# A change to a kernel

A Trainium2 kernel in raw Bass. Each change is traced through the code before it is run; then its result is given, and at the end why.

## The inputs

The reference program's inputs, by name, type and shape:

~~~text
x: float32 [2, 1024, 256]
ctx_768: float32 [2, 77, 192]
L0_xattn_Wq: float32 [256, 1024]
L0_xattn_Wk: float32 [192, 1024]
L0_xattn_Wv: float32 [192, 1024]
L0_xattn_Wo: float32 [1024, 256]
L0_xattn_bo: float32 [256]
L0_ffn_Ws1: float32 [256, 128]
L0_ffn_Ws2: float32 [128, 256]
L0_ffn_W1: float32 [8, 256, 128]
L0_ffn_W2: float32 [8, 128, 256]
L0_ffn_Wr: float32 [256, 8]
~~~

## The kernel

This version passes the check below. Parts that the changes do not touch are left out, as marked.

~~~python
from contextlib import ExitStack
import concourse.bass as bass
from concourse import mybir
from concourse.alu_op_type import AluOpType as ALU
F32 = mybir.dt.float32
F32R = mybir.dt.float32r
I32 = mybir.dt.int32
ACT = mybir.ActivationFunctionType
X = mybir.AxisListType.X
P = 128
EPS = 1e-5
def live(t, tiles):
    return not isinstance(t, int) or 0 <= t < tiles
def program(nc, x, x_t, ctx_p, wq_t, wk_p, wv_p, wo, bo, ws1, ws2, w1, w2, wr, out):
    B, TQ, D = x.shape
    TK = ctx_p.shape[2] // B
    H = wo.shape[0] // P
    HG = H // 2
    WB = wk_p.shape[2] // P
    E, _, FE = w1.shape
    DCH = D // P
    BK = B * TK
    HK = H * TK
    HALF = H // 2 * TK
    KC = -(-HK // P)
    KLAST = HK - (KC - 1) * P
    TILES = B * TQ // P
    TG = TILES // 4
    NL = FE + E
    SCALE2 = float(P) ** -0.5
    assert B == 2 and FE == P and TILES % 4 == 0 and HALF <= 512 and KC == 5 and DCH == 2
    GATE_STEPS = 9
    WARM_UP = 9
    HALFP = P // 2
    assert WB == HG + 2 and HG == 4
    PB = (KC - 1) * P
    XO = PB
    LO = XO + D
    HO = LO + P
    assert PB == 512 and HO + P == 1024
    with ExitStack() as ctx:
        def sb(name, shape, dt=F32):
            return ctx.enter_context(nc.sbuf_tensor(name, shape, dt))
        def psum(name, shape):
            return ctx.enter_context(nc.psum_tensor(name, shape, F32))
        def sem(name):
            return ctx.enter_context(nc.semaphore(name))
        ctx_sb = sb("ctx_sb", [P, 2, BK])
        wqt_sb = sb("wqt_sb", [P, H, D])
        wq_mean = sb("wq_mean", [P, 2, H])
        wo_sb = sb("wo_sb", [P, H, D])
        kt_sb = sb("kt_sb", [P, H, BK])
        vt_sb = sb("vt_sb", [P, H, BK])
        ut_sb = sb("ut_sb", [P, DCH, B, HK])
        a_hi = sb("a_hi", [P, DCH, B, HK], F32R)
        a_lo = sb("a_lo", [P, DCH, B, HK], F32R)
        u_hi = sb("u_hi", [P, B, KC, D], F32R)
        u_lo = sb("u_lo", [P, B, KC, D], F32R)
        bo_sb = sb("bo_sb", [P, D])
        wsr_sb = sb("wsr_sb", [P, DCH, NL])
        wsr_c = sb("wsr_c", [P, DCH, NL])
        ws2_sb = sb("ws2_sb", [P, D])
        ws2_hi = sb("ws2_hi", [P, D], F32R)
        ws2_lo = sb("ws2_lo", [P, D], F32R)
        ident = sb("ident", [P, P])
        mean_of = sb("mean_of", [P, P])
        pow_neg = sb("pow_neg", [P, 2])
        bn1 = sb("bn1", [P, 2, 6])
        mv1 = sb("mv1", [P, 2, 2])
        var1 = sb("var1", [P, TILES])
        rstd1 = sb("rstd1", [P, TILES])
        pow_pos = sb("pow_pos", [P, TILES])
        x_sb = sb("x_sb", [P, TILES, D])
        xt_sb = sb("xt_sb", [P, DCH, B, TQ])
        xb_sb = sb("xb_sb", [P, 2, D])
        x1_sb = sb("x1_sb", [P, TILES, D])
        assert TILES == 2 * H and H * D == 2 * H * P
        wk_sb = sb("wk_sb", [P, 2, WB, P])
        wv_sb = sb("wv_sb", [P, 2, WB, P])
        y_sb = sb("y_sb", [P, TILES, D])
        xt_hi = sb("xt_hi", [P, 2, DCH, P], F32R)
        xt_lo = sb("xt_lo", [P, 2, DCH, P], F32R)
        probs = sb("probs", [P, 2, KC * P])
        pt_hi = sb("pt_hi", [P, KC * P + P], F32R)
        pt_lo = sb("pt_lo", [P, KC * P + P], F32R)
        g_sb = sb("g_sb", [P, D])
        g_last = sb("g_last", [P, D])
        x1_tr = sb("x1_tr", [P, 2, D])
        h_relu = sb("h_relu", [P, 2, FE])
        h2 = sb("h2", [P, 2, FE])
        bn2 = sb("bn2", [P, 2, 6])
        mv2 = sb("mv2", [P, 2, 2])
        var2 = sb("var2", [P, 2])
        row_max = sb("row_max", [P, 2, H])
        neg_max = sb("neg_max", [P, 2, H])
        sums = sb("sums", [P, 2, H])
        recip = sb("recip", [P, 2, H])
        top8 = sb("top8", [P, 2, 8])
        rvar2 = sb("rvar2", [P, TILES])
        rstd2 = sb("rstd2", [P, TILES])
        logits = sb("logits", [P, TILES, E])
        gap = sb("gap", [P, TILES])
        gap_s = sb("gap_s", [P, TILES])
        gap_e = sb("gap_e", [P, TILES])
        gap_d = sb("gap_d", [P, TILES])
        gate = sb("gate", [P, TILES])
        gate_any = sb("gate_any", [P, 1])
        flag = sb("flag", [1, 1], I32)
        assert E == H and DCH * FE == D
        w1_sb = wqt_sb[:, :, :].rearrange("p e (c f) -> p e c f", c=DCH)
        w2_sb = wo_sb
        gate_e = sb("gate_e", [P, E])
        gate_max = sb("gate_max", [P, 1])
        r_bn = sb("r_bn", [P, 6])
        r_mv = sb("r_mv", [P, 2])
        xt_flat = xt_sb[:, 0, :, :].rearrange("p b n -> p (b n)")
        xn = x_sb[:, 0, :]
        xnt = x_sb[:, 1, :].rearrange("p (c n) -> p c n", c=DCH)
        hr = xt_flat[:, 0:E * P].rearrange("p (e n) -> p e n", e=E)
        s_ps = psum("s_ps", [P, 4, 512])
        g_ps = psum("g_ps", [P, 1024])
        o_ps = psum("o_ps", [P, 512])
        f_ps = psum("f_ps", [P, 512])
        routed_banks = [s_ps[:, 2, :], s_ps[:, 3, :], o_ps[:, :], f_ps[:, :]]
        once_banks = [g_ps[:, 0:512], g_ps[:, 512:1024], o_ps[:, :], f_ps[:, :]]
        a_banks = [s_ps[:, i, :] for i in range(4)] + once_banks
        u_bank = {(0, 0): once_banks[0], (0, 1): once_banks[1], (1, 0): once_banks[2], (1, 1): once_banks[3]}
        last_bank = s_ps[:, 3, :]
        wmean_bank = once_banks[2]
        ctx_in, wsr_in, wo_in, bo_in = (sem(n) for n in ("ctx_in", "wsr_in", "wo_in", "bo_in"))
        wk_in = [sem(f"wk_in{i}") for i in range(2)]
        wv_in = [sem(f"wv_in{i}") for i in range(2)]
        ws2_in = sem("ws2_in")
        wq_in = [sem(f"wq_in{i}") for i in range(2)]
        xt_in = [sem(f"xt_in{i}") for i in range(4)]
        x_in = [sem(f"x_in{i}") for i in range(4)]
        y_out = sem("y_out")
        w12_in = sem("w12_in")
        const_ready = sem("const_ready")
        fill_ready = sem("fill_ready")
        wmean_ready = sem("wmean_ready")
        ws2hi_ready, ws2lo_ready = sem("ws2hi_ready"), sem("ws2lo_ready")
# ... lines 143 to 176 left out
        bn2_done, mv2_done, var2_done, rvar2_done = (sem(n) for n in ("bn2_done", "mv2_done", "var2_done", "rvar2_done"))
        f_ready = sem("f_ready")
        last_ready = sem("last_ready")
        last_logits = sem("last_logits")
        relu_done, h2_ready = sem("relu_done"), sem("h2_ready")
        top_done, logits_done = sem("top_done"), sem("logits_done")
        gap_done = sem("gap_done")
        y_ready = sem("y_ready")
        gs = sem("gs")
        r_x, r_xt, r_xtc, r_h, r_hc, r_y, r_relu, r_acc, r_out, r_dve = (sem(n) for n in ("r_x", "r_xt", "r_xtc", "r_h", "r_hc", "r_y", "r_relu", "r_acc", "r_out", "r_dve"))
        def last_columns(t):
            return P if isinstance(t, int) and t < 2 else 2 * P
        LAST = TILES - 2
        def late(t):
            return isinstance(t, int) and t >= LAST
        def pt_bank(t, par, c):
            return s_ps[:, 2 * par, (c - 2) * P:(c - 1) * P] if late(t) and c >= 2 else g_ps[:, c * P:(c + 1) * P]
        def pt_count(t, pair):
            return LAST + 2 * (t - LAST) + pair + 1 if late(t) else t + 1
        def hidden_units(t):
            return o_ps[:, 0:P] if isinstance(t, int) and t == TILES - 1 else f_ps[:, D:D + FE]
        x_rows = x.rearrange("b (n p) d -> p n b d", p=P)
        out_rows = out.rearrange("b (n p) d -> p n b d", p=P)
        xt_rows = x_t.rearrange("(c p) (b n) -> p c b n", p=P, b=B)
        y_pairs = y_sb[:, :, :].rearrange("p (n b) d -> p n b d", b=B)
        x_pairs = x_sb[:, :, :].rearrange("p (n b) d -> p n b d", b=B)
        NB = TQ // P
        GB = NB // 4
        def pairs(eng, first, last, step):
            with eng.Fori(first // 2, last // 2) as j:
                for par in range(2):
                    step(2 * j + par, par)
        def wait_apart(eng, semaphore, count):
            eng.wait_ge(const_ready, 4)
            eng.wait_ge(semaphore, count)
        block = ctx.enter_context(nc.Block())
        @block.sync
        def _(sp):
            sp.dma_start(ctx_sb[:, :, :], ctx_p).then_inc(ctx_in, 16)
            for i in range(2):
                sp.dma_start(wk_sb[:, i, :, :].rearrange("p e c -> p (e c)"), wk_p[:, i, :]).then_inc(wk_in[i], 16)
            for i in range(2):
                sp.dma_start(wv_sb[:, i, :, :].rearrange("p e c -> p (e c)"), wv_p[:, i, :]).then_inc(wv_in[i], 16)
            for i in range(2):
                sp.dma_start(wqt_sb[:, i * H // 2:(i + 1) * H // 2, :],
                             wq_t.rearrange("(h p) d -> p h d", p=P)[:, i * H // 2:(i + 1) * H // 2, :]).then_inc(wq_in[i], 16)
            def load_x_t(i):
                for c in range(DCH):
                    sp.dma_start(xt_sb[:, c, :, i * GB * P:(i + 1) * GB * P],
                                 xt_rows[:, c, :, i * GB * P:(i + 1) * GB * P]).then_inc(xt_in[i], 16)
            def load_x(i):
                for b in range(B):
                    sp.dma_start(x_pairs[:, i * GB:(i + 1) * GB, b, :], x_rows[:, i * GB:(i + 1) * GB, b, :]).then_inc(x_in[i], 16)
            load_x_t(0)
            load_x(0)
            sp.dma_start(wo_sb[:, :, :], wo.rearrange("(h p) d -> p h d", p=P)).then_inc(wo_in, 16)
            sp.dma_start(wsr_sb[:, :, 0:FE], ws1.rearrange("(c p) f -> p c f", p=P)).then_inc(wsr_in, 16)
            sp.dma_start(wsr_sb[:, :, FE:NL], wr.rearrange("(c p) e -> p c e", p=P)).then_inc(wsr_in, 16)
            sp.dma_start(bo_sb[:, :], bo.rearrange("(a d) -> a d", a=1).broadcast_to([P, D])).then_inc(bo_in, 16)
            sp.dma_start(ws2_sb[:, :], ws2).then_inc(ws2_in, 16)
            for i in range(1, 4):
                load_x_t(i)
                load_x(i)
            def keep_x1(k):
                sp.wait_ge(x1_ready, 2 * k + 2)
                sp.dma_start(x1_sb[:, bass.ds(2 * k, 2), :], x1_tr[:, :, :]).then_inc(x1_kept, 16)
            def store(k):
                sp.wait_ge(y_ready, 2 * k + 2)
                sp.dma_start(out_rows[:, k, :, :], y_sb[:, bass.ds(2 * k, 2), :]).then_inc(y_out, 16)
            keep_x1(0)
            with sp.Fori(1, NB) as k:
                keep_x1(k)
                store(k - 1)
            for b in range(B):
                sp.wait_ge(y_ready, 2 * (NB - 1) + b + 1)
                sp.dma_start(out_rows[:, NB - 1, b, :], y_sb[:, 2 * (NB - 1) + b, :]).then_inc(y_out, 16)
            sp.wait_ge(y_out, 16 * (NB + 1))
            sp.wait_ge(gs, GATE_STEPS)
            any_open = sp.value_load(flag[0:1, 0:1], min_val=0, max_val=1)
            with sp.If(any_open > 0):
                sp.dma_start(w1_sb[:, :, :, :].rearrange("p e c f -> p (e c) f"),
                             w1.rearrange("e (c p) f -> p (e c) f", p=P)).then_inc(w12_in, 16)
                sp.dma_start(w2_sb[:, :, :], w2.rearrange("e p d -> p e d")).then_inc(w12_in, 16)
                with sp.Fori(0, NB) as k:
                    sp.wait_ge(r_acc, 2 * k + 2)
                    sp.dma_start(out_rows[:, k, :, :], y_sb[:, bass.ds(2 * k, 2), :]).then_inc(r_out, 16)
                sp.wait_ge(r_out, 16 * NB)
        @block.tensor
        def _(pe):
            def context_rows(w, w_in, banks, ready):
                for i in range(2):
                    pe.wait_ge(w_in[i], 16)
                    for j in range(HG):
                        h = HG * i + j
                        pe.matmul(banks[h // 2][:, (h % 2) * BK:(h % 2 + 1) * BK], w[:, i, j, :], ctx_sb[:, 0, :],
                                  start=h % 2 == 0, stop=False)
                    for j in range(2):
                        for half in range(2):
                            h = HG * i + 2 * half + j
                            rows = slice(half * HALFP, (half + 1) * HALFP)
                            mm = pe.matmul(banks[h // 2][:, j * BK:(j + 1) * BK], w[rows, i, HG + j, :],
                                           ctx_sb[rows, 1, :], start=False, stop=j == 1)
                            if j == 1:
                                mm.then_inc(ready, 1)
            def make_a():
                for h in range(H):
                    pe.wait_ge(wq_ready, h // (H // 2) + 1)
                    if h < 4:
                        pe.wait_ge(kt_copied, h + 1)
                    else:
                        pe.wait_ge(vt_copied, h - 3)
                    for c in range(DCH):
                        mm = pe.matmul(a_banks[h][:, c * BK:(c + 1) * BK], wqt_sb[:, h, c * P:(c + 1) * P],
                                       kt_sb[:, h, :], start=True, stop=True)
                    mm.then_inc(a_ready, 1)
            def three(out_ap, hi, lo, rhs_hi, rhs_lo, first, last):
                pe.matmul(out_ap, hi, rhs_hi, start=first, stop=False)
                pe.matmul(out_ap, lo, rhs_hi, start=False, stop=False)
                return pe.matmul(out_ap, hi, rhs_lo, start=False, stop=last)
            def make_ut():
                for h in range(H):
                    if h == 0:
                        pe.wait_ge(wo_in, 16)
                        pe.wait_ge(vt_copied, H // 2)
                    pe.wait_ge(alo_ready, H // 2 + h + 1) if h < H // 2 else pe.wait_ge(ut_copied, h - H // 2 + 1)
                    if h == 2:
                        pe.wait_ge(wsr_ready, 1)
                    for c in range(DCH):
                        mm = pe.matmul(once_banks[h % 4][:, c * BK:(c + 1) * BK], wo_sb[:, h, c * P:(c + 1) * P],
                                       vt_sb[:, h, :], start=True, stop=True)
                    mm.then_inc(ut_ready, 1)
            def u_chunk(b, c, to):
                rows = P if c < KC - 1 else KLAST
                for d in range(DCH):
                    mm = pe.transpose(to[0:rows, d * P:(d + 1) * P], ut_sb[:, d, b, c * P:c * P + rows], ident[:, :])
                return mm
            def make_u(b, i):
                pe.wait_ge(ut_copied, H // 2 + 2 * max(b, i) + i + 1)
                for c in (2 * i, 2 * i + 1):
                    mm = u_chunk(b, c, u_bank[b, i][:, (c % 2) * D:(c % 2 + 1) * D])
                mm.then_inc(u_ready[b], 1)
# ... lines 318 to 344 left out
            def transposes_x1(t, par, mm):
                if live(t - 1, TILES):
                    pe.wait_ge(x1_ready, t)
                    for c in range(DCH):
                        mm = pe.transpose(g_ps[:, XO + c * P:XO + (c + 1) * P],
                                          x1_tr[:, 1 - par, c * P:(c + 1) * P], ident[:, :])
                mm.then_inc(g_done, 1)
            def ffn_rows(t):
                pe.wait_ge(ptlo_last, t + 1)
                return three(f_ps[:, 0:D], pt_hi[:, KC * P:], pt_lo[:, KC * P:], ws2_hi[:, :], ws2_lo[:, :], True, True)
            def ffn(t, par):
                pe.wait_ge(g_ready, t)
                if not isinstance(t, int) or t >= 2:
                    pe.wait_ge(logits_done, t - 1)
                if not isinstance(t, int) or t >= 3:
                    pe.wait_ge(y_ready, t - 2)
                for c in range(DCH):
                    mm = pe.matmul(f_ps[:, D:D + NL], g_sb[:, c * P:(c + 1) * P], wsr_c[:, c, :],
                                   start=c == 0, stop=c == DCH - 1)
                if live(t - 2, TILES):
                    mm = ffn_rows(t)
                mm.then_inc(f_ready, 1)
            def attention(t, par):
# ... lines 368 to 371 left out
                for c in range(KC):
# ... lines 373 to 376 left out
                    k = slice(0, P if c < KC - 1 else KLAST)
                    mm = three(o_ps[:, 0:D], pt_hi[k, c * P:(c + 1) * P], pt_lo[k, c * P:(c + 1) * P],
                               u_hi[k, par, c, :], u_lo[k, par, c, :], c == 0, c == KC - 1)
                mm.then_inc(o_ready, 1)
            def step(t, par):
                mm = transposes(t, par)
                if live(t + 2, TILES):
                    if isinstance(t, int) and t == 1:
                        parts = ((1, 0), (1, 1))
                    else:
                        parts = ((0, 0), (0, 1), (1, 0), (1, 1))
                    scores(t + 2, par, parts[:1])
                    transposes_x1(t, par, mm)
                    scores(t + 2, par, parts[1:])
                else:
                    transposes_x1(t, par, mm)
                ffn(t, par)
                attention(t, par)
            pe.wait_ge(fill_ready, 1)
            for _ in range(WARM_UP):
                pe.matmul(f_ps[:, 0:P], mean_of[:, :], mean_of[:, :], start=True, stop=True)
            pe.wait_ge(ctx_in, 16)
            context_rows(wk_sb, wk_in, [s_ps[:, g, :] for g in range(4)], kt_ready)
# ... lines 400 to 404 left out
            for c in range(DCH):
                mm = pe.matmul(wmean_bank[:, 0:NL], mean_of[:, :], wsr_sb[:, c, :], start=c == 0, stop=c == DCH - 1)
            mm.then_inc(wmean_ready, 1)
            scores(0, 0, ((1, 0), (1, 1)))
# ... lines 409 to 420 left out
            scores(3, 1, ((0, 0), (0, 1)))
            pe.wait_ge(ulo_ready[1], 1)
            attention(0, 0)
            pe.wait_ge(ulo_ready[1], 2)
            step(1, 1)
            pe.wait_ge(ws2lo_ready, 1)
            pairs(pe, 2, TILES - 2, step)
            def turned_hidden(to, x1_t):
                for c in range(DCH):
                    mm = pe.matmul(to, wsr_c[:, c, 0:FE], x1_t[:, c * P:(c + 1) * P], start=c == 0, stop=c == DCH - 1)
                mm.then_inc(f_ready, 1)
            def late_logits(t, x1_t):
                for c in range(DCH):
                    mm = pe.matmul(s_ps[:, 2 * (t % 2) + 1, 0:E], x1_t[:, c * P:(c + 1) * P], wsr_c[:, c, FE:NL],
                                   start=c == 0, stop=c == DCH - 1)
                mm.then_inc(last_logits, 1)
            def late_rows(t):
                pe.wait_ge(h2_ready, t + 1)
                pe.matmul(s_ps[:, 2 * (t % 2), 0:D], h2[:, t % 2, :], ws2_sb[:, :], start=True, stop=True).then_inc(last_ready, 1)
            transposes_x1(LAST, 0, transposes(LAST, 0))
            attention(LAST, 0)
            ffn(LAST, 0)
            transposes_x1(LAST + 1, 1, transposes(LAST + 1, 1))
            attention(LAST + 1, 1)
            pe.wait_ge(g_ready, LAST + 1)
            pe.wait_ge(logits_done, LAST)
            pe.wait_ge(y_ready, LAST - 1)
            ffn_rows(LAST + 1)
            turned_hidden(f_ps[:, D:D + P], g_sb)
            transposes_x1(TILES, 0, None)
            late_logits(LAST, g_sb)
            pe.wait_ge(g_ready, TILES)
            turned_hidden(o_ps[:, 0:P], g_last)
            late_rows(LAST)
            late_rows(LAST + 1)
            late_logits(LAST + 1, g_last)
            pe.wait_ge(gs, GATE_STEPS - 2)
            pe.matmul(o_ps[0:1, 0:1], gate_any[:, 0:1], mean_of[:, 0:1], start=True, stop=True).then_inc(gs, 1)
            pe.wait_ge(gs, GATE_STEPS)
            any_open = pe.value_load(flag[0:1, 0:1], min_val=0, max_val=1)
            with pe.If(any_open > 0):
                pe.wait_ge(w12_in, 32)
                with pe.Fori(0, TILES) as t:
                    pe.wait_ge(r_x, t + 1)
                    for c in range(DCH):
                        mm = pe.transpose(g_ps[:, c * P:(c + 1) * P], xn[:, c * P:(c + 1) * P], ident[:, :])
                    mm.then_inc(r_xt, 1)
                    pe.wait_ge(r_xtc, t + 1)
                    for e in range(E):
                        for c in range(DCH):
                            mm = pe.matmul(s_ps[:, e // 4, (e % 4) * P:(e % 4 + 1) * P], w1_sb[:, e, c, :], xnt[:, c, :],
                                           start=c == 0, stop=c == DCH - 1)
                    mm.then_inc(r_h, 1)
                    pe.wait_ge(r_hc, t + 1)
                    for e in range(E):
                        mm = pe.matmul(routed_banks[e // 2][:, (e % 2) * D:(e % 2 + 1) * D], hr[:, e, :], w2_sb[:, e, :],
                                       start=True, stop=True)
                    mm.then_inc(r_y, 1)
        @block.scalar
        def _(act):
            def copy_transposes(t, par):
                if late(t) and t < TILES:
                    for pair in range(2):
                        act.wait_ge(pt_done, pt_count(t, pair))
                        act.activation(pt_hi[:, 2 * pair * P:2 * (pair + 1) * P], (g_ps[:, 0:2 * P], s_ps[:, 2 * par, 0:2 * P])[pair],
                                       ACT.Copy).then_inc(pthi_ready, 1)
                elif live(t, TILES):
                    act.wait_ge(pt_done, t + 1)
                    act.activation(pt_hi[:, 0:PB], g_ps[:, 0:PB], ACT.Copy).then_inc(pthi_ready, 1)
                act.wait_ge(g_done, t + 1)
                if isinstance(t, int) and t == TILES:
                    act.activation(g_last[:, :], g_ps[:, XO:XO + D], ACT.Copy).then_inc(g_ready, 1)
                elif live(t - 1, TILES):
                    act.activation(g_sb[:, :], g_ps[:, XO:XO + D], ACT.Copy).then_inc(g_ready, 1)
# ... lines 495 to 497 left out
            def exps(t, par, half):
                if half == 0:
                    act.wait_ge(negmax_ready, t + 1)
                for h in range(half * H // 2, (half + 1) * H // 2):
                    e = act.activation(probs[:, par, h * TK:(h + 1) * TK],
                                       s_ps[:, 2 * par + half, (h - half * H // 2) * TK:(h - half * H // 2 + 1) * TK],
                                       ACT.Exp, bias=neg_max[:, par, h:h + 1], scale=rstd1[:, bass.ds(t, 1)],
                                       accum_out=sums[:, par, h:h + 1])
                e.then_inc(exp_done, 1)
            def relu(t, par):
                act.wait_ge(f_ready, t + 1)
                act.activation(h_relu[:, par, :], hidden_units(t), ACT.Relu).then_inc(relu_done, 1)
            def step(t, par):
                copy_transposes(t, par)
                if live(t + 1, TILES):
                    exps(t + 1, 1 - par, 1)
                if live(t - 1, TILES):
                    relu(t - 1, 1 - par)
                if live(t + 2, TILES):
                    exps(t + 2, par, 0)
            def hi_of_u(b, i):
                act.wait_ge(u_ready[b], i + 1)
                act.activation(u_hi[:, b, 2 * i:2 * i + 2, :].rearrange("p c d -> p (c d)"), u_bank[b, i][:, :], ACT.Copy).then_inc(uhi_ready[b], 1)
            for g in range(H // 2):
                act.wait_ge(kt_ready, g + 1)
                act.activation(kt_sb[:, 2 * g:2 * g + 2, :].rearrange("p h n -> p (h n)"), s_ps[:, g, 0:2 * BK],
                               ACT.Copy, scale=SCALE2).then_inc(kt_copied, 1)
            for g in range(H // 2):
                act.wait_ge(vt_ready, g + 1)
                act.activation(vt_sb[:, 2 * g:2 * g + 2, :].rearrange("p h n -> p (h n)"), once_banks[g][:, 0:2 * BK],
                               ACT.Copy).then_inc(vt_copied, 1)
            for h in range(H):
                act.wait_ge(a_ready, h + 1)
                act.activation(a_hi[:, :, :, h * TK:(h + 1) * TK],
                               a_banks[h][:, 0:DCH * BK].rearrange("p (c b k) -> p c b k", c=DCH, b=B),
                               ACT.Copy).then_inc(ahi_ready, 1)
            act.wait_ge(ws2_in, 16)
            act.activation(ws2_hi[:, :], ws2_sb[:, :], ACT.Copy).then_inc(ws2hi_ready, 1)
            exps(0, 0, 0)
            exps(0, 0, 1)
            exps(1, 1, 0)
            exps(1, 1, 1)
            for b, i in ((0, 0), (0, 1), (1, 0)):
                hi_of_u(b, i)
            act.wait_ge(ulast_ready, 1)
            act.activation(u_hi[0:KLAST, :, KC - 1, :], last_bank[0:KLAST, :].rearrange("p (b d) -> p b d", b=B),
                           ACT.Copy).then_inc(ulasthi_ready, 1)
            copy_transposes(0, 0)
            hi_of_u(1, 1)
            exps(2, 0, 0)
            step(1, 1)
            pairs(act, 2, TILES - 2, step)
            for t in range(TILES - 2, TILES + 1):
                step(t, t % 2)
            act.wait_ge(gs, 3)
            act.activation(gap_e[:, :], gap_s[:, :], ACT.Exp).then_inc(gs, 1)
            act.wait_ge(gs, GATE_STEPS)
            any_open = act.value_load(flag[0:1, 0:1], min_val=0, max_val=1)
            with act.If(any_open > 0):
                with act.Fori(0, TILES) as t:
                    act.wait_ge(r_xt, t + 1)
                    act.activation(xnt, g_ps[:, 0:D].rearrange("p (c n) -> p c n", c=DCH), ACT.Copy).then_inc(r_xtc, 1)
                    act.wait_ge(r_h, t + 1)
                    for i in range(2):
                        a = act.activation(hr[:, 4 * i:4 * i + 4, :].rearrange("p e n -> p (e n)"), s_ps[:, i, :], ACT.Relu)
                    a.then_inc(r_relu, 1)
        @block.gpsimd
        def _(pool):
            def turned_x(t, par):
                if isinstance(t, int) and t % (2 * GB) == 0:
                    pool.wait_ge(xt_in[t // (2 * GB)], 32)
                if not isinstance(t, int) or t >= 2:
                    pool.wait_ge(s_ready, t - 1)
                src = xt_sb[:, :, par, bass.ds((t // 2) * P if isinstance(t, int) else block_col(t, par), P)]
                if isinstance(t, int) and t < 2:
                    pool.tensor_copy(xt_hi[:, par, :, :], src).then_inc(xthi_first, 1)
                    pool.wait_ge(xthi_first, t + 1)
                else:
                    pool.tensor_copy(xt_hi[:, par, :, :], src).then_inc(xthi_done, 1)
                    wait_apart(pool, xthi_done, t - 1)
                pool.tensor_tensor(xt_lo[:, par, :, :], src, xt_hi[:, par, :, :].bitcast(F32), ALU.subtract).then_inc(xt_ready, 1)
            def block_col(t, par):
                return (t - par) * (P // 2)
            def rstd_first(t):
                pool.wait_ge(var1_done, t + 1)
                pool.tensor_tensor(rstd1[:, t:t + 1], var1[:, t:t + 1], pow_neg[:, 0:1], ALU.pow).then_inc(rstd1_done, 1)
            def rstd_x(i):
                pool.wait_ge(var1_done, 2 * i + 2)
                at = bass.ds(2 * i, 2)
                pool.tensor_tensor(rstd1[:, at], var1[:, at], pow_neg[:, :], ALU.pow).then_inc(rstd1_done, 1)
            def normalise(t, par, half):
                pool.wait_ge(recip_ready, 2 * t + half + 1)
                rows = probs[:, par, half * HALF:(half + 1) * HALF].rearrange("p (h k) -> p h k", k=TK)
                hs = slice(half * H // 2, (half + 1) * H // 2)
                pool.tensor_tensor(rows, rows, recip[:, par, hs].unsqueeze(2).broadcast_to([P, H // 2, TK]),
                                   ALU.mult).then_inc(probs_ready, 1)
            def residual(t, par):
                pool.tensor_tensor(xb_sb[:, par, :], x_sb[:, t, :], bo_sb[:, :], ALU.add).then_inc(xb_ready, 1)
            def step(t, par):
                normalise(t, par, 0)
                if live(t + 2, TILES):
                    turned_x(t + 2, par)
                normalise(t, par, 1)
                residual(t, par)
# ... lines 602 to 632 left out
            for t in range(TILES - 2, TILES):
                step(t, t % 2)
            for tiles, done in ((slice(0, LAST), LAST), (slice(LAST, TILES), TILES)):
                pool.wait_ge(rvar2_done, done)
                pool.tensor_tensor(rstd2[:, tiles], rvar2[:, tiles], pow_pos[:, tiles], ALU.pow).then_inc(gs, 1)
        @block.vector
        def _(dve):
            def stats_x(t, par):
                dve.bn_stats(bn1[:, par, :], x_sb[:, t, :]).then_inc(bn1_done, 1)
            def aggregate_x(t, par):
                dve.bn_aggr(mv1[:, par, :], bn1[:, par, :]).then_inc(mv1_done, 1)
            def variance_x(t, par):
                dve.wait_ge(mv1_done, t + 1)
                dve.tensor_scalar(var1[:, bass.ds(t, 1)], mv1[:, par, 1:2], EPS, None, ALU.add).then_inc(var1_done, 1)
            def stats_x1(t, par):
                dve.wait_ge(x1_ready, t + 1)
                dve.bn_stats(bn2[:, par, :], x1_tr[:, par, :]).then_inc(bn2_done, 1)
            def aggregate_x1(t, par):
                wait_apart(dve, bn2_done, t + 1)
                dve.bn_aggr(mv2[:, par, :], bn2[:, par, :]).then_inc(mv2_done, 1)
            def variance_x1(t, par):
                dve.wait_ge(mv2_done, t + 1)
                dve.tensor_scalar(var2[:, par:par + 1], mv2[:, par, 1:2], EPS, None, ALU.add).then_inc(var2_done, 1)
            def rvar_x1(t, par):
                dve.wait_ge(var2_done, t + 1)
                dve.reciprocal(rvar2[:, bass.ds(t, 1)], var2[:, par:par + 1]).then_inc(rvar2_done, 1)
            def maxima(t, par):
                dve.wait_ge(s_ready, t + 1)
                dve.tensor_reduce(row_max[:, par, :].rearrange("p (i h) -> p i h", i=2),
                                  s_ps[:, 2 * par:2 * par + 2, 0:HALF].rearrange("p i (h k) -> p i h k", k=TK),
                                  X, ALU.max).then_inc(max_done, 1)
            def neg_maxima(t, par):
                if isinstance(t, int) and t < TG:
                    dve.wait_ge(rstd1_done, t + 1)
                dve.wait_ge(max_done, t + 1)
                dve.tensor_scalar(neg_max[:, par, :], row_max[:, par, :], rstd1[:, bass.ds(t, 1)], -1.0,
                                  ALU.mult, ALU.mult).then_inc(negmax_ready, 1)
            def reciprocals(t, par, half):
                dve.wait_ge(exp_done, 2 * t + half + 1)
                hs = slice(half * H // 2, (half + 1) * H // 2)
                dve.reciprocal(recip[:, par, hs], sums[:, par, hs]).then_inc(recip_ready, 1)
            def lo_of_transposes(t, par):
                if late(t):
                    for pair in range(2):
                        at = slice(2 * pair * P, 2 * (pair + 1) * P)
                        dve.wait_ge(pthi_ready, pt_count(t, pair))
                        dve.tensor_tensor(pt_lo[:, at], (g_ps[:, 0:2 * P], s_ps[:, 2 * par, 0:2 * P])[pair], pt_hi[:, at].bitcast(F32),
                                          ALU.subtract).then_inc(ptlo_ready, 1)
                    return
                dve.wait_ge(pthi_ready, t + 1)
                dve.tensor_tensor(pt_lo[:, 0:PB], g_ps[:, 0:PB], pt_hi[:, 0:PB].bitcast(F32),
                                  ALU.subtract).then_inc(ptlo_ready, 1)
            def lo_of_last(t, par):
                dve.wait_ge(pthi_last, t + 1)
                n = last_columns(t)
                dve.tensor_tensor(pt_lo[:, PB:PB + n], g_ps[:, LO:LO + n], pt_hi[:, PB:PB + n].bitcast(F32),
                                  ALU.subtract).then_inc(ptlo_last, 1)
            def attended(t, par):
                dve.wait_ge(o_ready, t + 1)
                dve.wait_ge(xb_ready, t + 1)
                if not isinstance(t, int) or t >= 2:
                    dve.wait_ge(x1_kept, 8 * (t - par))
                dve.tensor_tensor(x1_tr[:, par, :], o_ps[:, 0:D], xb_sb[:, par, :], ALU.add).then_inc(x1_ready, 1)
            def squares(t, par):
                dve.wait_ge(relu_done, t + 1)
                dve.tensor_tensor(h2[:, par, :], hidden_units(t), h_relu[:, par, :], ALU.mult).then_inc(h2_ready, 1)
            def top_logits(t, par):
                if late(t):
                    dve.wait_ge(last_logits, t - LAST + 1)
                    rows = s_ps[:, 2 * par + 1, 0:E]
                else:
                    wait_apart(dve, f_ready, t + 1)
                    rows = f_ps[:, D + FE:D + NL]
                dve.max(top8[:, par, :], rows).then_inc(top_done, 1)
                dve.tensor_copy(logits[:, t, :], rows).then_inc(logits_done, 1)
            def logit_gap(t, par):
                dve.wait_ge(top_done, t + 1)
                dve.tensor_scalar(gap[:, bass.ds(t, 1)], top8[:, par, 1:2], top8[:, par, 0:1], None, ALU.subtract).then_inc(gap_done, 1)
            def result(t, par):
                if late(t):
                    dve.wait_ge(last_ready, t - LAST + 1)
                    rows = s_ps[:, 2 * par, 0:D]
                    x1_rows = x1_tr[:, par, :]
                else:
                    dve.wait_ge(f_ready, t + 2)
                    rows = f_ps[:, 0:D]
                    dve.wait_ge(x1_kept, 8 * (t - par) + 16)
                    x1_rows = x1_sb[:, t, :]
                dve.wait_ge(rvar2_done, t + 1)
                dve.scalar_tensor_tensor(out=y_sb[:, t, :], in0=rows, scalar=rvar2[:, bass.ds(t, 1)],
                                         in1=x1_rows, op0=ALU.mult, op1=ALU.add).then_inc(y_ready, 1)
            def step(t, par, ahead=None):
                lo_of_transposes(t, par)
                if live(t - 1, TILES):
                    stats_x1(t - 1, 1 - par)
                if ahead:
                    stats_x(t + ahead, par)
                lo_of_last(t, par)
                if live(t - 1, TILES):
                    aggregate_x1(t - 1, 1 - par)
                if ahead:
                    dve.wait_ge(bn1_done, t + ahead + 1)
                maxima(t + 2, par)
                if ahead:
                    aggregate_x(t + ahead, par)
                reciprocals(t + 1, 1 - par, 1)
                if live(t - 1, TILES):
                    variance_x1(t - 1, 1 - par)
                neg_maxima(t + 2, par)
                if ahead:
                    variance_x(t + ahead, par)
                if live(t - 1, TILES):
                    rvar_x1(t - 1, 1 - par)
                    squares(t - 1, 1 - par)
                    top_logits(t - 1, 1 - par)
                attended(t, par)
                if live(t - 1, TILES):
                    logit_gap(t - 1, 1 - par)
                if live(t - 2, TILES):
                    result(t - 2, par)
                reciprocals(t + 2, par, 0)
            def all_stats_x(t, par):
                stats_x(t, par)
                dve.wait_ge(bn1_done, t + 1)
                aggregate_x(t, par)
                variance_x(t, par)
            def lo_of_u(b, i):
                dve.wait_ge(uhi_ready[b], i + 1)
                at = (slice(None), b, slice(2 * i, 2 * i + 2), slice(None))
                dve.tensor_tensor(u_lo[at], u_bank[b, i][:, :].rearrange("p (c d) -> p c d", c=2), u_hi[at].bitcast(F32),
                                  ALU.subtract).then_inc(ulo_ready[b], 1)
            dve.memset(mean_of[:, :], 1.0 / D).then_inc(fill_ready, 1)
            dve.memset(probs[:, :, HK:KC * P], 0.0).then_inc(fill_ready, 1)
            for i in range(2):
                hs = slice(i * H // 2, (i + 1) * H // 2)
                dve.wait_ge(wq_in[i], 16)
                dve.tensor_reduce(wq_mean[:, 0, hs], wqt_sb[:, hs, :], X, ALU.add).then_inc(wqs, 1)
                dve.wait_ge(wqs, 2 * i + 1)
                dve.tensor_scalar(wq_mean[:, 1, hs], wq_mean[:, 0, hs], 1.0 / D, None, ALU.mult).then_inc(wqs, 1)
                dve.wait_ge(wqs, 2 * i + 2)
                dve.tensor_tensor(wqt_sb[:, hs, :], wqt_sb[:, hs, :],
                                  wq_mean[:, 1, hs].unsqueeze(2).broadcast_to([P, H // 2, D]), ALU.subtract).then_inc(wq_ready, 1)
            for h in range(H):
                dve.wait_ge(ahi_ready, h + 1)
                at = (slice(None), slice(None), slice(None), slice(h * TK, (h + 1) * TK))
                dve.tensor_tensor(a_lo[at], a_banks[h][:, 0:DCH * BK].rearrange("p (c b k) -> p c b k", c=DCH, b=B),
                                  a_hi[at].bitcast(F32), ALU.subtract).then_inc(alo_ready, 1)
            dve.wait_ge(x_in[0], 32)
            all_stats_x(0, 0)
            dve.wait_ge(wmean_ready, 1)
            dve.tensor_tensor(wsr_c[:, :, :], wsr_sb[:, :, :],
                              wmean_bank[:, 0:NL].unsqueeze(1).broadcast_to([P, DCH, NL]), ALU.subtract).then_inc(wsr_ready, 1)
            maxima(0, 0)
            neg_maxima(0, 0)
            all_stats_x(1, 1)
            maxima(1, 1)
            neg_maxima(1, 1)
            for h in range(H):
                dve.wait_ge(ut_ready, h + 1)
                dve.tensor_copy(ut_sb[:, :, :, h * TK:(h + 1) * TK],
                                once_banks[h % 4][:, 0:DCH * BK].rearrange("p (c b k) -> p c b k", c=DCH, b=B)).then_inc(ut_copied, 1)
                if h == 2:
                    reciprocals(0, 0, 0)
                if h == 5:
                    reciprocals(0, 0, 1)
            reciprocals(1, 1, 0)
            all_stats_x(2, 0)
# ... lines 800 to 809 left out
            neg_maxima(2, 0)
            lo_of_u(1, 1)
            all_stats_x(3, 1)
            attended(0, 0)
            all_stats_x(4, 0)
            reciprocals(2, 0, 0)
            step(1, 1, TG)
            dve.wait_ge(x_in[2], 32)
            dve.wait_ge(x_in[3], 32)
            with dve.Fori(1, (TILES - TG) // 2) as j:
                dve.wait_ge(rstd1_done, j + TG)
                for par in range(2):
                    step(2 * j + par, par, TG)
            dve.wait_ge(rstd1_done, TILES // 2 + 2)
            for t in range(TILES - 4, LAST):
                step(t, t % 2)
            for t in (LAST, LAST + 1):
                par = t % 2
                lo_of_transposes(t, par)
                if t > LAST:
                    top_logits(t - 2, par)
                    result(t - 3, 1 - par)
                    logit_gap(t - 2, par)
                lo_of_last(t, par)
                if t > LAST:
                    attended(t, par)
                stats_x1(t - 1, 1 - par)
                if t == LAST:
                    aggregate_x1(t - 1, 1 - par)
                    variance_x1(t - 1, 1 - par)
                    rvar_x1(t - 1, 1 - par)
                    reciprocals(t + 1, 1 - par, 1)
                    attended(t, par)
                    squares(t - 1, 1 - par)
            squares(LAST, 0)
            stats_x1(LAST + 1, 1)
            for part in (aggregate_x1, variance_x1, rvar_x1):
                for t in (LAST, LAST + 1):
                    part(t, t % 2)
            squares(LAST + 1, 1)
            result(LAST - 1, 1)
            for part in (result, top_logits, logit_gap):
                for t in (LAST, LAST + 1):
                    part(t, t % 2)
            dve.wait_ge(gs, 2)
            dve.wait_ge(gap_done, TILES)
            dve.tensor_tensor(gap_s[:, :], gap[:, :], rstd2[:, :], ALU.mult).then_inc(gs, 1)
            dve.wait_ge(gs, 4)
            dve.tensor_scalar(gap_d[:, :], gap_e[:, :], 1.0, None, ALU.add).then_inc(gs, 1)
            dve.wait_ge(gs, 5)
            dve.tensor_scalar(gate[:, :], gap_d[:, :], 1.0, None, ALU.is_le).then_inc(gs, 1)
            dve.wait_ge(gs, 6)
            dve.tensor_reduce(gate_any[:, :], gate[:, :], X, ALU.max).then_inc(gs, 1)
            dve.wait_ge(gs, 8)
            dve.tensor_scalar(flag[:, :], o_ps[0:1, 0:1], 0.0, None, ALU.is_gt).then_inc(gs, 1)
            dve.wait_ge(gs, GATE_STEPS)
            any_open = dve.value_load(flag[0:1, 0:1], min_val=0, max_val=1)
            with dve.If(any_open > 0):
                dve.wait_ge(x1_kept, 16 * NB)
                with dve.Fori(0, TILES) as t:
                    dve.bn_stats(r_bn[:, :], x1_sb[:, t, :]).then_inc(r_dve, 1)
                    dve.tensor_reduce(gate_max[:, :], logits[:, t, :], X, ALU.max).then_inc(r_dve, 1)
                    dve.wait_ge(r_dve, 11 * t + 2)
                    dve.tensor_scalar(gate_e[:, :], logits[:, t, :], gate_max[:, 0:1], gate[:, bass.ds(t, 1)],
                                      ALU.is_equal, ALU.mult).then_inc(r_dve, 1)
                    dve.bn_aggr(r_mv[:, :], r_bn[:, :]).then_inc(r_dve, 1)
                    dve.wait_ge(r_dve, 11 * t + 4)
                    dve.tensor_scalar(xn, x1_sb[:, t, :], r_mv[:, 0:1], rstd2[:, bass.ds(t, 1)],
                                      ALU.subtract, ALU.mult).then_inc(r_x, 1)
                    dve.wait_ge(r_relu, t + 1)
                    dve.tensor_tensor(hr[:, :, :], hr[:, :, :], hr[:, :, :], ALU.mult).then_inc(r_hc, 1)
                    dve.wait_ge(r_y, t + 1)
                    for e in range(E):
                        acc = dve.scalar_tensor_tensor(
                            out=y_sb[:, t, :], in0=routed_banks[e // 2][:, (e % 2) * D:(e % 2 + 1) * D],
                            scalar=gate_e[:, e:e + 1], in1=y_sb[:, t, :], op0=ALU.mult, op1=ALU.add)
                        if e < E - 1:
                            acc.then_inc(r_dve, 1)
                            dve.wait_ge(r_dve, 11 * t + 5 + e)
                    acc.then_inc(r_acc, 1)
    return nc
def kernel(x, ctx_768, L0_xattn_Wq, L0_xattn_Wk, L0_xattn_Wv, L0_xattn_Wo, L0_xattn_bo,
           L0_ffn_Ws1, L0_ffn_Ws2, L0_ffn_W1, L0_ffn_W2, L0_ffn_Wr):
    import numpy as np
    from concourse import bacc
    from concourse.bass_utils import run_bass_kernel_spmd
    def context_rows(c):
        return np.stack([c[:P], np.concatenate([c[P:], c[P:]])], axis=1)
    def weight_rows(w):
        halves = w.reshape(w.shape[0], 2, -1, P)
        tail = halves[P:].reshape(P // 2, 2, 2, 2, P).transpose(2, 0, 1, 3, 4).reshape(P, 2, 2, P)
        return np.concatenate([halves[:P], tail], axis=2).reshape(P, 2, -1)
# ... lines 902 to 913 left out
    ins = [nc.dram_tensor(name, a.shape, mybir.dt.from_np(a.dtype), kind="ExternalInput").ap() for name, a in arrays.items()]
    out = nc.dram_tensor("out", x.shape, mybir.dt.from_np(x.dtype), kind="ExternalOutput").ap()
    program(nc, *ins, out)
    result = run_bass_kernel_spmd(nc, [arrays], core_ids=[0])
    return result.results[0]["out"]
~~~

## The check

Each version is built for the chip and then run in the instruction-level simulator with its race detector on. The run must end, and the outputs must be finite and agree with the reference within bounds. A version can fail by a data race, a semaphore race, a deadlock, NaN or inf, wrong values, a read of memory that it has not written, or a refusal by the build. The simulator fills memory that was never written with NaN and refuses most reads of bytes that still belong to an earlier tile.

## Change 1, to the kernel above

~~~diff
--- before.py
+++ after.py
@@ -29,7 +29,7 @@
     NL = FE + E
     SCALE2 = float(P) ** -0.5
     assert B == 2 and FE == P and TILES % 4 == 0 and HALF <= 512 and KC == 5 and DCH == 2
-    GATE_STEPS = 9
+    GATE_STEPS = 7
     WARM_UP = 9
     HALFP = P // 2
     assert WB == HG + 2 and HG == 4
@@ -102,9 +102,8 @@
         gap = sb("gap", [P, TILES])
         gap_s = sb("gap_s", [P, TILES])
         gap_e = sb("gap_e", [P, TILES])
-        gap_d = sb("gap_d", [P, TILES])
         gate = sb("gate", [P, TILES])
-        gate_any = sb("gate_any", [P, 1])
+        ones = sb("ones", [P, 1])
         flag = sb("flag", [1, 1], I32)
         assert E == H and DCH * FE == D
         w1_sb = wqt_sb[:, :, :].rearrange("p e (c f) -> p e c f", c=DCH)
@@ -247,12 +246,11 @@
             with sp.Fori(1, NB) as k:
                 keep_x1(k)
                 store(k - 1)
-            for b in range(B):
-                sp.wait_ge(y_ready, 2 * (NB - 1) + b + 1)
-                sp.dma_start(out_rows[:, NB - 1, b, :], y_sb[:, 2 * (NB - 1) + b, :]).then_inc(y_out, 16)
+            sp.wait_ge(y_ready, TILES)
+            sp.dma_start(out_rows[:, NB - 1, 1, :], y_sb[:, LAST + 1, :]).then_inc(y_out, 16)
+            sp.wait_ge(gs, GATE_STEPS)
+            any_open = sp.value_load(flag[0:1, 0:1], min_val=0, max_val=P)
             sp.wait_ge(y_out, 16 * (NB + 1))
-            sp.wait_ge(gs, GATE_STEPS)
-            any_open = sp.value_load(flag[0:1, 0:1], min_val=0, max_val=1)
             with sp.If(any_open > 0):
                 sp.dma_start(w1_sb[:, :, :, :].rearrange("p e c f -> p (e c) f"),
                              w1.rearrange("e (c p) f -> p (e c) f", p=P)).then_inc(w12_in, 16)
@@ -452,12 +450,12 @@
             pe.wait_ge(g_ready, TILES)
             turned_hidden(o_ps[:, 0:P], g_last)
             late_rows(LAST)
+            late_logits(LAST + 1, g_last)
             late_rows(LAST + 1)
-            late_logits(LAST + 1, g_last)
             pe.wait_ge(gs, GATE_STEPS - 2)
-            pe.matmul(o_ps[0:1, 0:1], gate_any[:, 0:1], mean_of[:, 0:1], start=True, stop=True).then_inc(gs, 1)
+            pe.matmul(o_ps[0:1, 0:TILES], ones[:, :], gate[:, :], start=True, stop=True).then_inc(gs, 1)
             pe.wait_ge(gs, GATE_STEPS)
-            any_open = pe.value_load(flag[0:1, 0:1], min_val=0, max_val=1)
+            any_open = pe.value_load(flag[0:1, 0:1], min_val=0, max_val=P)
             with pe.If(any_open > 0):
                 pe.wait_ge(w12_in, 32)
                 with pe.Fori(0, TILES) as t:
@@ -549,10 +547,12 @@
             pairs(act, 2, TILES - 2, step)
             for t in range(TILES - 2, TILES + 1):
                 step(t, t % 2)
+            act.wait_ge(y_ready, LAST + 1)
+            act.dma_start(out_rows[:, NB - 1, 0, :], y_sb[:, LAST, :]).then_inc(y_out, 16)
             act.wait_ge(gs, 3)
             act.activation(gap_e[:, :], gap_s[:, :], ACT.Exp).then_inc(gs, 1)
             act.wait_ge(gs, GATE_STEPS)
-            any_open = act.value_load(flag[0:1, 0:1], min_val=0, max_val=1)
+            any_open = act.value_load(flag[0:1, 0:1], min_val=0, max_val=P)
             with act.If(any_open > 0):
                 with act.Fori(0, TILES) as t:
                     act.wait_ge(r_xt, t + 1)
@@ -762,6 +762,7 @@
                 dve.tensor_tensor(u_lo[at], u_bank[b, i][:, :].rearrange("p (c d) -> p c d", c=2), u_hi[at].bitcast(F32),
                                   ALU.subtract).then_inc(ulo_ready[b], 1)
             dve.memset(mean_of[:, :], 1.0 / D).then_inc(fill_ready, 1)
+            dve.memset(ones[:, :], 1.0).then_inc(fill_ready, 1)
             dve.memset(probs[:, :, HK:KC * P], 0.0).then_inc(fill_ready, 1)
             for i in range(2):
                 hs = slice(i * H // 2, (i + 1) * H // 2)
@@ -841,29 +842,31 @@
                     reciprocals(t + 1, 1 - par, 1)
                     attended(t, par)
                     squares(t - 1, 1 - par)
+            aggregate_x1(LAST, 0)
+            variance_x1(LAST, 0)
+            rvar_x1(LAST, 0)
             squares(LAST, 0)
+            result(LAST - 1, 1)
             stats_x1(LAST + 1, 1)
-            for part in (aggregate_x1, variance_x1, rvar_x1):
-                for t in (LAST, LAST + 1):
-                    part(t, t % 2)
+            aggregate_x1(LAST + 1, 1)
             squares(LAST + 1, 1)
-            result(LAST - 1, 1)
-            for part in (result, top_logits, logit_gap):
-                for t in (LAST, LAST + 1):
-                    part(t, t % 2)
+            variance_x1(LAST + 1, 1)
+            rvar_x1(LAST + 1, 1)
+            top_logits(LAST, 0)
+            result(LAST, 0)
+            result(LAST + 1, 1)
+            top_logits(LAST + 1, 1)
+            for t in (LAST, LAST + 1):
+                logit_gap(t, t % 2)
             dve.wait_ge(gs, 2)
             dve.wait_ge(gap_done, TILES)
             dve.tensor_tensor(gap_s[:, :], gap[:, :], rstd2[:, :], ALU.mult).then_inc(gs, 1)
             dve.wait_ge(gs, 4)
-            dve.tensor_scalar(gap_d[:, :], gap_e[:, :], 1.0, None, ALU.add).then_inc(gs, 1)
-            dve.wait_ge(gs, 5)
-            dve.tensor_scalar(gate[:, :], gap_d[:, :], 1.0, None, ALU.is_le).then_inc(gs, 1)
+            dve.tensor_scalar(gate[:, :], gap_e[:, :], 1.0, 1.0, ALU.add, ALU.is_le).then_inc(gs, 1)
             dve.wait_ge(gs, 6)
-            dve.tensor_reduce(gate_any[:, :], gate[:, :], X, ALU.max).then_inc(gs, 1)
-            dve.wait_ge(gs, 8)
-            dve.tensor_scalar(flag[:, :], o_ps[0:1, 0:1], 0.0, None, ALU.is_gt).then_inc(gs, 1)
+            dve.tensor_reduce(flag[:, :], o_ps[0:1, 0:TILES], X, ALU.max).then_inc(gs, 1)
             dve.wait_ge(gs, GATE_STEPS)
-            any_open = dve.value_load(flag[0:1, 0:1], min_val=0, max_val=1)
+            any_open = dve.value_load(flag[0:1, 0:1], min_val=0, max_val=P)
             with dve.If(any_open > 0):
                 dve.wait_ge(x1_kept, 16 * NB)
                 with dve.Fori(0, TILES) as t:
~~~

### Trace

1. Diff in order.
- `GATE_STEPS` goes from 9 to 7.
- `gap_d` and `gate_any` go; `ones` [P,1] arrives.
- SP tail: one store (b=1) after `y_ready` TILES. The waits on `gs` and the flag load now precede the `y_out` wait, and `max_val` becomes P.
- PE tail: `late_logits(LAST + 1)` moves before `late_rows(LAST + 1)`. The gate matmul becomes ones × gate into `o_ps[0:1, 0:TILES]`.
- ACT: new wait on `y_ready` and a store of tile LAST, before the Exp; load bound P.
- DVE start: memset of `ones` between the two existing `fill_ready` memsets.
- DVE tail: LAST's statistics, `result(LAST - 1)`, and the logits and results are reordered. The gate is one two-op `tensor_scalar`; the flag is a max reduce from PSUM to I32.

2. Gate counts. Pool adds gs 1 and 2; `gap_s` waits 2 and gives 3; ACT waits 3 and gives 4. `gate` waits 4 and gives 5. PE waits GATE_STEPS-2 = 5 and gives 6. The flag reduce waits 6 and gives 7. All loads wait 7. Two DVE increments left, and the constant dropped by two. Every stage follows the previous one, so no wait can be met by a foreign increment.

3. `ones`. It is written by `dve.memset(ones[:, :], 1.0)` near DVE's start. PE reads it after gs 5, posted by the much later DVE `gate` instruction. The Trainium skill gives VectorE a strict FIFO and requires completion-attached increments; `gate` also sits behind waits such as gs 4. Those intervening waits depend on far later DVE work, so the memset has long landed. PE also reads `gate`, whose own increment is gs 5.

4. `fill_ready`. The memset of the probs pad moves from increment 2 to 3. The printed wait is `pe.wait_ge(fill_ready, 1)`, for `mean_of`, still increment 1. Could an unseen wait for 2 now miss the pad? `transposes` and parts of the prologue are left out and are not guessed at. On printed lines, tile probabilities come from Pool's `normalise`, which waits for `recip_ready`, posted by DVE reciprocals behind the pad memset and many waits. A consumer of normalised probabilities inherits that order.

5. Gate operands. lhsT [128,1], rhs [128,TILES] and output [1,TILES] agree: K=128, M=1, N=TILES. H = E and TILES = 2H; `HG == 4` with HG = H // 2 gives H=8 and TILES=16. Both operands are F32 in SBUF and the output is F32 in one bank. The bank held hidden units of tile 15, read by ACT relu and DVE squares. `squares(LAST + 1, 1)` waits for that relu and precedes `gate` on DVE, so gs 5 closes the reuse.

6. Values. The two-op gate computes (gap_e + 1) <= 1. The Trainium skill states fp32 internal compute for VectorE, so the sum rounds as the stored `gap_d` did. Each column sum counts open rows, an integer from 0 to 128, exact in fp32. The max over 16 columns is at most P, matching `max_val=P`, and positive exactly when a gate is open. The output is 4-byte I32 [1,1] in SBUF. The operation is max, not an addition, so no low-precision sum arises. The accumulator-read restriction on int32 concerns another instruction.

7. `y_ready`. The steps give results 0..LAST-3 (0..11). The unrolled t=15 iteration gives `result(12)`, the tail 13, 14, 15. Counts: 13, then 14, 15, 16. ACT's wait LAST+1 = 15 means tile 14 is written. SP's wait 16 covers tile 15. `2 * (NB - 1) + 1` = 15 = LAST+1, so both stores hit the old rows and disjoint DRAM.

8. `y_out`. Seven stores come from k=0..6, one from SP, one from ACT: 9 × 16 = 144 = 16*(NB+1). The only wait is for this total, so sharing between two queues cannot let a partial count pass. Can the routed branch write `y_sb` or `out` under a store? SP waits for `y_out` before `sp.If`. DVE's first accumulation waits `r_y`, from PE after `w12_in` 32, from DMAs issued inside that If. The chain is intact.

9. ACT blocking. After `step(TILES)` ACT has posted relu 15, then waits y_ready 15. DVE's `result(LAST)` needs `last_ready` 1, `rvar2_done` 15 and earlier work; none needs the later Exp. PE's `late_rows(LAST)` needs `h2_ready` 15, from squares(14), whose relu is posted. No cycle. An ACT-issued plain store is HWDGE, legal.

10. DVE statistics. `stats_x1(14)` ran in the t=15 iteration, so `bn2_done` is 15. aggregate(14) waits 15, variance 15, rvar 15. Then stats(15) raises 16, and aggregate, variance and rvar wait 16. Slots `bn2[:, 1]`, `mv2[:, 1]` were consumed for tile 13 at t=14. Pool's `rvar2_done` waits of 14 and 16 remain met in order.

11. `result(LAST - 1)` earlier. It waits f_ready 15: ffn 1..14 give 14, the first `turned_hidden` gives 15, after `ffn_rows(LAST + 1)`. It reads `f_ps`; does ACT's relu(14) share the bank at that time? The preceding `squares(LAST, 0)` waited `relu_done` 15, so that read is over. PE writes `f_ps` no more before the branch. `x1_kept` 8*12+16 = 112 was already required by attended(15), before keep 7 could issue, so keep 7 cannot fill it early.

12. Late PE order. Logits 14 use bank 1, rows 14 bank 0, logits 15 bank 3, rows 15 bank 2. Bank 3 was last needed by tile 15's maxima and second-half exponentials, whose normalised result feeds its attended tile; that attended tile feeds `g_last`, awaited by `g_ready` TILES. So moving the logits earlier is safe. Rows 15 still wait h2_ready 16.
DVE reads bank 1, 0, 2, 3 in turn, each after `last_logits` 1, `last_ready` 1, `last_ready` 2, `last_logits` 2. No bank has a concurrent writer. top_done 15 and 16 precede both gaps, and gap_done reaches 16. PE posts every one without needing a DVE item behind these.

13. Weighing. The riskiest new access is ACT's store of `y_sb[:, LAST, :]` against routed rewriting, closed by `sp.wait_ge(y_out, 16 * (NB + 1))` ahead of `sp.If`. Residual doubt lies in unseen `fill_ready` waits and the I32 reduce. No fault follows from printed lines; the forecast is a pass.

Verdict before the run: it passes the check (chance of passing: 86 in 100).

### Result

The version passed the check. It also gave the right result on a Trainium2 chip.

## Why change 1 passed

A near version failed with a data race:

~~~text
PsumBankConflict: PSUM bank conflict (core 0): DVE READ(f_ps) and the earlier Activation READ(f_ps) both use PSUM bank 7, partitions 0-31, and nothing orders them: the earlier instruction is Activation instruction #214 and engine DVE is only synchronized with Activation instructions through #213.
Prior Instruction I-879 : ACT Activation wait:S[f_ready]>=15 out=[dt.float32@h_relu_set:[[256, 128], [1, 128]]] in=[dt.float32@f_ps_set+256:[[512, 128], [1, 128]], 0, 1, 0] func=ActivationFunctionType.Relu  update:S[relu_done]++1
[cut]
~~~

From that version to this one:

~~~diff
--- before.py
+++ after.py
@@ -843,11 +843,14 @@
                     attended(t, par)
                     squares(t - 1, 1 - par)
+            aggregate_x1(LAST, 0)
+            variance_x1(LAST, 0)
+            rvar_x1(LAST, 0)
+            squares(LAST, 0)
             result(LAST - 1, 1)
-            squares(LAST, 0)
             stats_x1(LAST + 1, 1)
-            for part in (aggregate_x1, variance_x1, rvar_x1):
-                for t in (LAST, LAST + 1):
-                    part(t, t % 2)
+            aggregate_x1(LAST + 1, 1)
             squares(LAST + 1, 1)
+            variance_x1(LAST + 1, 1)
+            rvar_x1(LAST + 1, 1)
             top_logits(LAST, 0)
             result(LAST, 0)
~~~

The place that could most easily have broken is `result(LAST - 1, 1)`, tile 13. It reads `rows = f_ps[:, 0:D]` on DVE. Its wait is `f_ready` 15, and that same count releases ACT's relu of tile 14, which reads `f_ps[:, D:D + FE]`. The columns differ, but both reads fall in one bank, and `f_ready` orders each reader only behind PE, not behind the other. The Trainium skill's PSUM page states that any two engines on one bank and quadrant collide on the chip, two reads at disjoint columns included.

The line that keeps it right is `squares(LAST, 0)` placed before `result(LAST - 1, 1)`: `squares` does `dve.wait_ge(relu_done, t + 1)`, here 15, so the ACT read has completed. The near version had `result` first. Its message shows the ACT Relu with `f_ready>=15` on `f_ps_set+256`, and DVE synchronized only through #213 while that read is #214. The message as printed does not show the DVE instruction; by the code it is `result(LAST - 1, 1)`, the one `f_ps` read that the diff moves from ahead of the `relu_done` 15 wait to behind it. The kernel before the change was protected by the same order, with `squares(LAST, 0)` ahead of `result(LAST - 1, 1)`.

The trace in hindsight. The forecast was right. Step 11 decided it: it asked whether ACT's relu of tile 14 shares the bank and closed it with `relu_done` 15 from `squares(LAST, 0)`. Its counts hold: ffn 1 to 14 plus one `turned_hidden` is 15, and 8*12+16 is 112. The nine `y_out` stores, 144, and the gs chain to 7 also recount correctly. Step 13 named ACT's store as the riskiest access, although the near run shows the break at the point of step 11. Step 4 left unseen `fill_ready` waits open; the pass, in the simulator and on the chip, shows no failure from them or from the I32 reduce.

To carry over. When a DVE tail is reordered, check each PSUM read that moves for another engine reading other columns of the same bank under the same PE count, and find the wait that orders the two readers with each other.
